# A change to a kernel

A Trainium2 kernel in raw Bass. Each change is traced through the code before it is run; then its result is given, and at the end why.

## The reference

~~~python
import numpy as np
import jax
import jax.numpy as jnp
def _softmax(x, axis=-1):
    return jax.nn.softmax(x, axis=axis)
def _gelu(x):
    return jax.nn.gelu(x, approximate=True)
def _silu(x):
    return jax.nn.silu(x)
def _sigmoid(x):
    return jax.nn.sigmoid(x)
def _layernorm(x, axis=-1, eps=1e-5):
    m = jnp.mean(x, axis=axis, keepdims=True)
    v = jnp.var(x, axis=axis, keepdims=True)
    return (x - m) / jnp.sqrt(v + eps)
def _scatter_add(tgt, idx, src, axis=0):
    return tgt.at[idx].add(src)
def _segment_sum(src, seg, n):
    return jax.ops.segment_sum(src, seg, n)
kernel_name = 'mk_adj_preln_d1_adj_256_5315cd'
def setup_inputs(seed: int = 0):
    np.random.seed(seed)
    _w = jnp.asarray
    def _rec_inputs():
        import jax
        import jax.numpy as jnp
        _gk = jax.random.key(seed)
        x = -0.0005207 + 1.001 * jax.random.normal(jax.random.fold_in(_gk, 1), (8192, 256), jnp.float32)
        _a = jax.random.bernoulli(jax.random.fold_in(_gk, 2), 0.00390625, (8192, 8192))
        adj = _a.astype(jnp.int32)
        return x, adj
    x, adj = _rec_inputs()
    def _L0_gnn_setup():
        import jax, jax.numpy as jnp
        import numpy as np
        N, F_IN, F_OUT = (8192, 256, 256)
        ALPHA = 0.2
        NEG = -9000000000000000.0
        key = jax.random.key(seed)
        k1, k2, k3, k4, k5 = jax.random.split(key, 5)
        h = jax.random.normal(k1, (N, F_IN), dtype=jnp.float32)
        adj = jax.random.randint(k2, (N, N), 0, 2, dtype=jnp.int32)
        W_w = jax.random.normal(k3, (F_IN, F_OUT), dtype=jnp.float32) / np.sqrt(F_IN)
        W_b = jax.random.normal(k4, (F_OUT,), dtype=jnp.float32) * 0.01
        a = jax.random.normal(k5, (2 * F_OUT, 1), dtype=jnp.float32) / np.sqrt(2 * F_OUT)
        return {'h': h, 'adj': adj, 'W_w': W_w, 'W_b': W_b, 'a': a}
    _L0_gnn_all = _L0_gnn_setup()
    _L0_gnn_in = {k: v for k, v in _L0_gnn_all.items() if k in ('W_w', 'W_b', 'a', )}
    del _L0_gnn_all
    return {
        "x": x,
        "adj": adj,
        "L0_gnn_W_w": _L0_gnn_in["W_w"],
        "L0_gnn_W_b": _L0_gnn_in["W_b"],
        "L0_gnn_a": _L0_gnn_in["a"],
    }
def reference(x, adj, L0_gnn_W_w, L0_gnn_W_b, L0_gnn_a):
    import jax
    import jax.numpy as jnp
    def _L0_gnn_ref(h, adj, W_w, W_b, a):
        import jax, jax.numpy as jnp
        import numpy as np
        N, F_IN, F_OUT = (8192, 256, 256)
        ALPHA = 0.2
        NEG = -9000000000000000.0
        Wh = h @ W_w + W_b
        a1 = a[:F_OUT, 0]
        a2 = a[F_OUT:, 0]
        e = jax.nn.leaky_relu((Wh @ a1)[:, None] + (Wh @ a2)[None, :], negative_slope=ALPHA)
        attention = jnp.where(adj > 0, e, NEG)
        attention = jax.nn.softmax(attention, axis=1)
        h_prime = attention @ Wh
        return h_prime
    h = jnp.maximum(_layernorm(x, axis=-1), 0.0)
    x = x + _L0_gnn_ref(h, adj, L0_gnn_W_w, L0_gnn_W_b, L0_gnn_a)
    return x
_drawn_inputs = setup_inputs
def setup_inputs(seed=0):
    import zlib
    import numpy as np
    out = dict(_drawn_inputs(seed))
    spreads = {}
    factors = {'L0_gnn_W_b': 6.633}
    for name, (base, spread) in spreads.items():
        noise = np.random.default_rng([zlib.crc32(name.encode()), seed]).standard_normal(out[name].shape)
        drawn = base * np.exp(spread * noise) if base else spread * noise
        out[name] = jnp.asarray(drawn.astype(out[name].dtype))
    for name, factor in factors.items():
        out[name] = (out[name] * factor).astype(out[name].dtype)
    return out
~~~

## The kernel

This version passes the check below. Parts that the changes do not touch are left out, as marked.

~~~python
import concourse.bass as bass
from concourse import mybir
from contextlib import ExitStack
F32 = mybir.dt.float32
F16 = mybir.dt.float16
BF16 = mybir.dt.bfloat16
I32 = mybir.dt.int32
ALU = mybir.AluOpType
ACT = mybir.ActivationFunctionType
AX = mybir.AxisListType
RMAX = bass.bass_isa.ReduceOp.max
RADD = bass.bass_isa.ReduceOp.add
P = 128
QP = 32
NQ = P // QP
SLOPE = 0.2
# ... lines 17 to 22 stand in the diff
    F2 = F + 2
    SLOT = F2
    JQ = N // NQ
    NB = JQ // QP
    G = 8
    NG = NB // G
    R = 2 * P
    NSB = N // R
    NR = N // P
    SQ = NSB // NQ
# ... lines 33 to 38 stand in the diff
    adj_v = adj.rearrange("(s q r) (a g j) -> s a g r q j", q=R // QP, r=QP, a=NQ, g=NG)
    srow = nc.dram_tensor("neg_s_rows", [NQ, SQ * R], F32)
    srow_by_block = srow.ap().rearrange("a (w i) -> (a w) i", w=SQ)
    ctx = ExitStack()
    with ctx:
        def sb(name, shape, dt):
            return ctx.enter_context(nc.sbuf_tensor(name, shape, dt))
        def sem(name):
            return ctx.enter_context(nc.semaphore(name))
        X = sb("X", [P, NB, 4 * SLOT], F16)
        Xp = X[:, :, :].rearrange("p b (k f) -> p b k f", k=4)
# ... lines 50 to 52 left out
        wh = Xw[:, :, F2:F2 + F]
        wh_one = Xw[:, :, F2:F2 + F1]
        s_in = Xw[:, :, F2 + F]
        t_in = Xw[:, :, F2 + F1]
        flat_hi_0 = sb("flat_hi_0", [P, AHEAD, F2], F16)
        def flat_hi(b, first=False):
            return flat_hi_0[:, b, 0:F1] if first else Xp[:, b - AHEAD, 3, 0:F1]
        nat = sb("adj_rows", [P, 2, R // QP, G * QP], I32)
        rows16 = sb("adj_rows16", [P, 2, 4, G * QP, 2], BF16)
        cols16 = sb("adj_cols16", [P, G, R], BF16)
        side = sb("side", [P, G, R], BF16)
        masks = sb("masks", [P, 4, 2, G, R], BF16)
        neg_s = sb("neg_s", [P, R], F32)
        neg_s_stage = sb("neg_s_stage", [P, R], F32)
        part = sb("part", [P, 2, 2, F1], F32)
        xres = sb("xres", [P, 2, F], F32)
        res = sb("res", [P, 2, F], F32)
        den = sb("den", [P, 4, 2], F32)
        sum_wh = sb("sum_wh", [P, F], F32)
        t_j = sb("t_j", [P, NB], F32)
# ... lines 73 to 81 stand in the diff
            for d in shape:
                size *= d
            v = free[:, at:at + size]
            if len(shape) == 2:
                v = v.rearrange("p (a b) -> p a b", a=shape[0])
# ... lines 87 to 115 stand in the diff
        ps_hT, ps_wh = ps[0:2], ps[2:4]
        s_par = sem("params_loaded")
        s_x = [sem(f"x_loaded{k}") for k in range(NB // XG)]
        s_nat = [sem(f"adj_loaded{k}") for k in range(2)]
        s_srow = sem("neg_s_rows_stored")
        s_stage = sem("neg_s_staged")
# ... lines 122 to 156 stand in the diff
        s_relu = sem("adj_read")
        s_cast = sem("adj_cast")
# ... lines 159 to 161 left out
        s_ns = sem("neg_s_ready")
        s_mul = sem("half_unit_multiplied")
        s_ev = [sem(f"acc{e}_evacuated") for e in range(2)]
# ... lines 165 to 169 left out
        def _(sp):
# ... lines 171 to 179 left out
            def load_adj(sblk, g):
                for q in range(NQ):
                    sp.dma_start(nat[QP * q:QP * (q + 1), g % 2, :, :], adj_v[sblk, q, g]).then_inc(s_nat[g % 2], 16)
            def stage_neg_s(sblk):
                sp.dma_start(neg_s_stage[:, :], srow_by_block[bass.ds(sblk, 1), :].broadcast_to([P, R])).then_inc(s_stage, 16)
            def load_xres(sblk):
                sp.dma_start(xres[:, :, :], x_rows[sblk]).then_inc(s_xres, 16)
            def store(sblk):
                sp.dma_start(out_rows[sblk], res[:, :, :]).then_inc(s_out, 16)
            for g in range(NG):
                if g >= 2:
# ... lines 191 to 200 stand in the diff
                for g in range(NG):
                    sp.wait_ge(s_relu, 2 * NG * s + 2 * (g - 1))
                    load_adj(s, g)
                    if g == 0:
                        sp.wait_ge(s_ns, s)
                        stage_neg_s(s)
                    if g == 5:
                        sp.wait_ge(s_res, s)
                        store(s - 1)
                sp.wait_ge(s_out, 16 * s)
                load_xres(s)
            sp.wait_ge(s_res, NSB)
            store(NSB - 1)
            sp.wait_ge(s_out, 16 * NSB)
        @block.gpsimd
        def _(pool):
            nc.gpsimd.memset(ident[:, :], 0.0).then_inc(s_ident, 1)
# ... lines 218 to 254 stand in the diff
                    act.wait_ge(s_ht, b - 1)
                nc.scalar.activation(h[:, k, :], x_in[:, b, :], ACT.Relu, scale=rstd[:, bass.ds(b, 1)],
                                     bias=shift[:, bass.ds(b, 1)]).then_inc(s_h, 1)
            def copy_hT(b, k, first):
                act.wait_ge(s_ht, b + 1)
# ... lines 260 to 287 stand in the diff
                    act.wait_ge(s_tr, n - 1)
                for e in range(2):
                    nc.scalar.activation(rows16[:, g % 2, :, :, e], nat[:, g % 2, 4 * e:4 * e + 4, :],
                                         ACT.Relu).then_inc(s_relu, 1)
# ... lines 292 to 337 stand in the diff
                    if g == 1:
                        evacuate(s - 1)
            evacuate(NSB - 1)
        @block.vector
        def _(dve):
            steps = [0]
            def step(ins):
# ... lines 345 to 350 stand in the diff
                    step(nc.vector.tensor_tensor_reduce(out=prod[:, :], in0=Wx[:, k, 0:F], in1=a_row[:, n, :],
                                                        scale=1.0, scalar=0.0, op0=ALU.mult, op1=ALU.add,
                                                        accum_out=Wx[:, k, F + n:F + n + 1]))
            for n in range(2):
# ... lines 355 to 365 stand in the diff
                cols = slice(k * XG, (k + 1) * XG)
                dve.wait_ge(s_bn, (k + 1) * XG)
                for n in range(XG):
# ... lines 369 to 376 stand in the diff
                dve.wait_ge(s_norm, k + 1)
# ... lines 378 to 449 stand in the diff
                dve.wait_ge(s_m, 2 * n)
                src = rows16[:, g % 2].rearrange("p q j e -> p q (j e)").bitcast(I32)
                nc.vector.transpose(cols16[:, :, :].rearrange("p b i -> p (b i)").bitcast(I32)
                                    .rearrange("p (b q r) -> p q b r", b=G, q=4),
                                    src.rearrange("p q (b c) -> p q b c", b=G)).then_inc(s_tr, 1)
                if not first_use:
                    dve.wait_ge(s_mul, 2 * n - 6)
                for b in range(G):
                    col = slice(g * G + b, g * G + b + 1)
                    ins = nc.vector.tensor_scalar(side[:, b, :], neg_s[:, :], t_j[:, col], p_j[:, col],
                                                  ALU.is_lt, ALU.mult)
                ins.then_inc(s_side, 1)
                dve.wait_ge(s_tr, n + 1)
                dve.wait_ge(s_side, n + 1)
# ... lines 464 to 470 stand in the diff
                dve.wait_ge(s_hi2, b + 1)
                dve.wait_ge(s_lo1, b + 1)
                nc.vector.scalar_tensor_tensor(out=Xp[:, b, 2, 0:F1], in0=wh_one[:, b, :], scalar=c_j[:, 1, bass.ds(b, 1)],
                                               in1=flat_hi(b, first), op0=ALU.mult, op1=ALU.subtract).then_inc(s_X, 1)
            def finish(sblk):
                base = EPI * sblk
                for e in range(2):
                    dve.wait_ge(s_ev[e], 2 * sblk + 4)
                total = part[:, :, 0, :]
                nc.vector.tensor_tensor(total, part[:, :, 0, :], part[:, :, 1, :], ALU.add).then_inc(s_epi, 1)
# ... lines 481 to 486 left out
                nc.vector.reciprocal(den[:, 2, :], den[:, 1, :]).then_inc(s_epi, 1)
                dve.wait_ge(s_epi, base + 4)
                nc.vector.tensor_tensor(den[:, 3, :], den[:, 0, :], den[:, 2, :], ALU.mult).then_inc(s_epi, 1)
                dve.wait_ge(s_xres, 16 * sblk + 16)
                for e in range(2):
                    ins = nc.vector.scalar_tensor_tensor(out=res[:, e, :], in0=part[:, e, 0, 0:F], scalar=den[:, 2, e:e + 1],
                                                         in1=xres[:, e, :], op0=ALU.mult, op1=ALU.add)
                ins.then_inc(s_epi, 1)
                dve.wait_ge(s_epi, base + 6)
                for e in range(2):
                    ins = nc.vector.scalar_tensor_tensor(out=res[:, e, :], in0=sum_wh[:, :], scalar=den[:, 3, e:e + 1],
# ... lines 498 to 520 stand in the diff
                    unit_masks(NG * s + g, g, False)
# ... lines 522 to 525 left out
        def _(pe):
            pe.wait_ge(s_ident, 2)
            def transpose_h(b, k, first):
                pe.wait_ge(s_h, b + 1)
                if not first:
                    pe.wait_ge(s_hT, b - 1)
                for c in range(KF):
                    ins = nc.tensor.transpose(ps_hT[k][:, c * P:(c + 1) * P], h[:, k, c * P:(c + 1) * P], ident[:, :])
                ins.then_inc(s_ht, 1)
            def project(b, k, first):
                pe.wait_ge(s_hT, b + 1)
                if not first:
                    pe.wait_ge(s_wh, b - 1)
                for c in range(KF):
# ... lines 540 to 575 stand in the diff
                for g in range(NG):
                    pe.wait_ge(s_m, 2 * (NG * s + g + 1 - NG))
                    pe.wait_ge(s_X, G * (g + 1))
                    for e in range(2):
                        if g == 0:
                            pe.wait_ge(s_ev[e], 2 * s)
                        for b in range(G):
                            for k in range(2):
                                lhsT = masks[:, g % 4, k, b, :].rearrange("p (i e) -> p e i", e=2)[:, e, :]
                                c = g * G + b
                                parts = [Xp[:, c, 0, 0:F1], Xp[:, c, 1, 0:F1]] if k == 0 else \
                                    [flat_hi(c, c < AHEAD), Xp[:, c, 2, 0:F1]]
                                for n, rhs in enumerate(parts):
                                    ins = nc.tensor.matmul(acc[e][k][:, 0:F1], lhsT, rhs, start=(c == 0 and n == 0),
# ... lines 590 to 606 left out
~~~

## The check

Each version is built for the chip and then run in the instruction-level simulator with its race detector on. The run must end, and the outputs must be finite and agree with the reference within bounds. A version can fail by a data race, a semaphore race, a deadlock, NaN or inf, wrong values, a read of memory that it has not written, or a refusal by the build. The simulator fills memory that was never written with NaN and refuses most reads of bytes that still belong to an earlier tile. The race detector takes semaphore waits and drains, with what follows from them, as order. Queue order serves between TensorE's matmuls and transposes, except in the row-tile case below; on another engine it does not order a compute instruction's write after an earlier compute instruction's read, whatever the distance. It also counts as data races, when nothing orders them, two engines on one PSUM bank and 32-partition quadrant, reads included; two matmuls from different row tiles of one tiling mode into one bank and quadrant; and two Pool instructions in which different Q7 cores both read or both write the same 16 partitions, the cores being counted from each operand's start partition. A wait on an engine's compute instruction covers its earlier compute instructions. Most reads of SBUF or PSUM bytes last written under another tensor's name are refused, padding included.

## Change 1, to the kernel above

~~~diff
--- before.py
+++ after.py
@@ -17,6 +17,15 @@
 EPS = 1e-5
 EXPONENT = 0x7F800000
 HEADROOM = 2.0 ** 11
+def walk(eng, lo, hi, cuts, body):
+    edges = [lo] + [c for c in sorted(set(cuts)) if lo < c < hi] + [hi]
+    for at, until in zip(edges, edges[1:]):
+        yield at
+        if until - at == 1:
+            body(at, at)
+        else:
+            with eng.Fori(at, until) as pair:
+                body(pair, at)
 def gat_layer(nc, x, adj, W_w, W_b, a, out):
     N, F = x.shape
     F1 = F + 1
@@ -33,6 +42,11 @@
     KF = F // P
     XG = 16
     AHEAD = 3
+    NP = NB // 2
+    NK = NB // XG
+    GP = XG // 2
+    LAG = GP + 2
+    FIRSTS = [LAG, LAG + 1, LAG + 2]
     x_cols = x.rearrange("(a b c) f -> a c b f", a=NQ, b=NB)
     x_rows = x.rearrange("(s e m) f -> s m e f", e=2, m=P)
     out_rows = out.rearrange("(s e m) f -> s m e f", e=2, m=P)
@@ -73,9 +87,14 @@
         p_j = sb("p_j", [P, NB], F32)
         c_j = sb("c_j", [P, 2, NB], F32)
         uv = sb("uv", [P, 2, NR], F32)
-        ext = sb("ext", [P, 2], F32)
-        top = sb("top", [P, 2], F32)
+        ext = sb("ext", [P, 1], F32)
+        top = sb("top", [P, 1], F32)
         sc = sb("sc", [P, 12], F32)
+        power = sb("power", [P, XG + 2], F32)
+        sq = sc[:, 2:4]
+        norm_w, norm_wa2 = sc[:, 2:3], sc[:, 3:4]
+        wh_bound, x_bound, half_scale = sc[:, 4:5], sc[:, 6:7], sc[:, 7:8]
+        reach, t_min = sc[:, 5:6], sc[:, 8:9]
         free = masks[:, :, :, :, :].rearrange("p n k b r -> p (n k b r)").bitcast(F32)
         def carve(at, *shape):
             size = 1
@@ -87,29 +106,32 @@
             if len(shape) == 3:
                 v = v.rearrange("p (a b c) -> p a b c", a=shape[0], b=shape[1])
             return v, at + size
-        w_max = 4 * 2 * G * R // 2
+        SLOTW = 2 * G * R // 2
         a_row, at = carve(0, 2, F)
         prod, at = carve(at, F)
-        h, at = carve(at, 2, F)
-        hT, at = carve(at, 2, F)
         st, at = carve(at, XG, 6)
-        guard, at = carve(at, 2, NR)
         mv, at = carve(at, XG, 2)
         rstd, at = carve(at, NB)
         shift, at = carve(at, NB)
-        wh_sum, at = carve(at, 2, F)
-        ones, at = carve(at, P)
-        srow_sb, at = carve(at, SQ * R)
-        diag, at = carve(at, SQ * R)
         Wx, at = carve(at, KF, F2)
         bias, at = carve(at, F2)
-        ident, at = carve(at, P)
-        quad, at = carve(at, NQ)
         t_c, at = carve(at, NB)
         neg_sj, at = carve(at, NB)
         two_over_p, at = carve(at, NB)
+        assert at <= SLOTW
+        h, at = carve(SLOTW, 2, F)
+        hT, at = carve(at, 2, F)
+        ident, at = carve(at, P)
+        wh_sum, at = carve(at, 2, F)
+        ones, at = carve(at, P)
+        guard, at = carve(at, 2, NR)
         s_i, at = carve(at, NR)
-        assert at <= w_max, (at, w_max)
+        quad, at = carve(at, NQ)
+        assert at <= 2 * SLOTW
+        diag, at = carve(2 * SLOTW, SQ * R)
+        wsq, _ = carve(2 * SLOTW, KF, F2)
+        srow_sb, at = carve(3 * SLOTW, SQ * R)
+        assert at <= 4 * SLOTW
         acc = [[ctx.enter_context(nc.psum_tensor(f"acc{e}{k}", [P, 512], F32)) for k in range(2)]
                for e in range(2)]
         ps = [ctx.enter_context(nc.psum_tensor(f"ps{i}", [P, 512], F32)) for i in range(4)]
@@ -122,35 +144,39 @@
         s_xres = sem("xres_loaded")
         s_out = sem("out_stored")
         s_ident = sem("ident_step")
-        s_wsq = sem("w_squares_in_partition")
-        s_wsq_all = sem("w_squares_summed")
-        s_wnorm = sem("w_norm_ready")
+        s_wsq = sem("w_squares_ready")
+        s_wsq_ps = sem("w_squares_in_psum")
+        s_wsq_f = sem("w_squares_scaled")
+        s_wnorm = sem("w_norms_ready")
+        s_bound = sem("t_bound_ready")
+        s_reach = sem("reach_ready")
+        s_wsum_ps = sem("sum_wh_in_psum")
+        s_wsum = sem("sum_wh_ready")
+        s_ns0_ps = sem("first_neg_s_in_psum")
+        s_ext = sem("extremes_ready")
+        s_top = sem("extremes_of_all_ready")
+        s_uvx = sem("row_exponents_ready")
+        s_uv = sem("row_factors_ready")
+        s_chain = sem("vector_chain")
+        s_bn = sem("bn_step")
         s_var = sem("variance_ready")
-        s_std = sem("std_ready")
+        s_rstd = sem("rstd_ready")
         s_norm = sem("norm_factors_ready")
         s_diag = sem("diag_ready")
         s_srow_ps = sem("neg_s_rows_in_psum")
         s_scol_ps = sem("neg_s_columns_in_psum")
-        s_wsum_ps = sem("sum_wh_in_psum")
         s_srow_sb = sem("neg_s_rows_ready")
         s_si = sem("s_i_ready")
-        s_wsum = sem("sum_wh_ready")
-        s_ext = sem("extremes_ready")
-        s_top = sem("extremes_of_all_ready")
-        s_dt = sem("t_centred")
+        s_dt = sem("t_shifted")
         s_exp = sem("column_exps_ready")
-        s_uvx = sem("row_exponents_ready")
-        s_uv = sem("row_factors_ready")
         s_c = sem("column_factors_ready")
-        s_chain = sem("vector_chain")
-        s_bn = sem("bn_step")
         s_h = sem("h_ready")
         s_ht = sem("h_transposed")
         s_hT = sem("hT_ready")
         s_whp = sem("wh_in_psum")
         s_wh = sem("wh_ready")
         s_sum = sem("wh_summed")
-        s_hi1 = sem("steep_hi_ready")
+        s_hi1 = [sem(f"steep_hi_ready{k}") for k in range(2)]
         s_hi2 = sem("flat_hi_ready")
         s_lo1 = sem("steep_lo_ready")
         s_X = sem("X_ready")
@@ -191,10 +217,9 @@
                     sp.wait_ge(s_relu, 2 * (g - 1))
                 load_adj(0, g)
                 if g == 1:
-                    sp.wait_ge(s_srow_sb, 1)
+                    sp.wait_ge(s_srow_sb, NK)
                     sp.dma_start(srow.ap(), srow_sb[0:NQ, :]).then_inc(s_srow, 16)
                     sp.wait_ge(s_srow, 16)
-                    stage_neg_s(0)
                 if g == 6:
                     load_xres(0)
             with sp.Fori(1, NSB) as s:
@@ -218,37 +243,42 @@
             pool.wait_ge(s_ident, 1)
             nc.gpsimd.affine_select(out=ident[:, :], in_=ident[:, :], compare_op=ALU.not_equal, fill=1.0, base=0,
                                     pattern=[[-1, P]], channel_multiplier=1).then_inc(s_ident, 1)
-            pool.wait_ge(s_wsq, 1)
-            nc.gpsimd.partition_all_reduce(sc[:, 1:2], sc[:, 0:1], P, RADD).then_inc(s_wsq_all, 1)
-            def add_wh(b, k, first):
-                pool.wait_ge(s_wh, b + 1)
-                if first:
-                    nc.gpsimd.tensor_copy(wh_sum[:, k, :], wh[:, b, :]).then_inc(s_sum, 1)
-                else:
-                    pool.wait_ge(s_sum, b - 1)
-                    nc.gpsimd.tensor_tensor(wh_sum[:, k, :], wh_sum[:, k, :], wh[:, b, :], ALU.add).then_inc(s_sum, 1)
-            for k in range(2):
-                add_wh(k, k, True)
-            with pool.Fori(1, NB // 2) as pair:
-                for k in range(2):
-                    add_wh(2 * pair + k, k, False)
-            pool.wait_ge(s_ext, 1)
-            nc.gpsimd.partition_all_reduce(top[:, :], ext[:, :], P, RMAX).then_inc(s_top, 1)
-            pool.wait_ge(s_c, 1)
-            for b in range(NB):
-                nc.gpsimd.tensor_scalar(Xp[:, b, 0, 0:F1], wh_one[:, b, :], c_j[:, 0, b:b + 1], None,
-                                        ALU.mult).then_inc(s_hi1, 1)
+            nc.gpsimd.memset(power[:, 0:XG], -0.5).then_inc(s_ident, 1)
+            nc.gpsimd.memset(power[:, XG:XG + 2], 0.5).then_inc(s_ident, 1)
+            pool.wait_ge(s_ident, 4)
+            pool.wait_ge(s_wsq_f, 1)
+            nc.gpsimd.tensor_tensor(sq, sq, power[:, XG:XG + 2], ALU.pow).then_inc(s_wnorm, 1)
+            def root(k):
+                pool.wait_ge(s_var, k + 1)
+                v = rstd[:, k * XG:(k + 1) * XG]
+                nc.gpsimd.tensor_tensor(v, v, power[:, 0:XG], ALU.pow).then_inc(s_rstd, 1)
+            root(0)
+            for pair in range(NP + LAG):
+                if pair % GP == GP // 2 and pair < NP - GP:
+                    root(pair // GP + 1)
+                if pair < NP:
+                    for k in range(2):
+                        b = 2 * pair + k
+                        pool.wait_ge(s_wh, b + 1)
+                        if pair == 0:
+                            nc.gpsimd.tensor_copy(wh_sum[:, k, :], wh[:, b, :]).then_inc(s_sum, 1)
+                        else:
+                            pool.wait_ge(s_sum, b - 1)
+                            nc.gpsimd.tensor_tensor(wh_sum[:, k, :], wh_sum[:, k, :], wh[:, b, :], ALU.add).then_inc(s_sum, 1)
+                if pair == NP + 1:
+                    pool.wait_ge(s_ext, 1)
+                    nc.gpsimd.partition_all_reduce(top[:, :], ext[:, :], P, RMAX).then_inc(s_top, 1)
+                if pair >= LAG:
+                    b = 2 * (pair - LAG) + 1
+                    pool.wait_ge(s_c, b // XG + 1)
+                    nc.gpsimd.tensor_scalar(Xp[:, b, 0, 0:F1], wh_one[:, b, :], c_j[:, 0, b:b + 1], None,
+                                            ALU.mult).then_inc(s_hi1[1], 1)
         @block.scalar
         def _(act):
-            act.wait_ge(s_par, 16 * (KF + 3))
-            nc.scalar.activation(xres[:, :, :], Wx[:, :, 0:F], ACT.Square, accum_out=sc[:, 0:1]).then_inc(s_wsq, 1)
-            act.wait_ge(s_wsq_all, 1)
-            nc.scalar.activation(sc[:, 2:3], sc[:, 1:2], ACT.Sqrt, scale=float(F)).then_inc(s_wnorm, 1)
-            def std(k):
-                act.wait_ge(s_var, k + 1)
-                v = rstd[:, k * XG:(k + 1) * XG]
-                nc.scalar.activation(v, v, ACT.Sqrt).then_inc(s_std, 1)
-            std(0)
+            act.wait_ge(s_chain, 1 + 2 * KF)
+            nc.scalar.activation(wsq, Wx, ACT.Square).then_inc(s_wsq, 1)
+            act.wait_ge(s_wnorm, 1)
+            nc.scalar.activation(reach, norm_wa2, ACT.Exp, scale=2.0 * SLOPE).then_inc(s_reach, 1)
             act.wait_ge(s_norm, 1)
             def normalise(b, k, first):
                 if not first:
@@ -260,28 +290,33 @@
                 if not first:
                     act.wait_ge(s_whp, b - 1)
                 nc.scalar.copy(hT[:, k, :], ps_hT[k][:, 0:F]).then_inc(s_hT, 1)
-            normalise(0, 0, True)
-            normalise(1, 1, True)
-            copy_hT(0, 0, True)
-            normalise(2, 0, False)
-            copy_hT(1, 1, True)
-            def pairs(lo, hi):
-                with act.Fori(lo, hi) as pair:
-                    for k in range(2):
-                        normalise(2 * pair + k + 1, (k + 1) % 2, False)
-                        copy_hT(2 * pair + k, k, False)
-            at_pair = 1
-            for k in range(1, NB // XG):
-                turn = k * XG // 2
-                pairs(at_pair, turn - 2)
-                std(k)
-                pairs(turn - 2, turn - 1)
-                act.wait_ge(s_norm, k + 1)
-                at_pair = turn - 1
-            pairs(at_pair, NB // 2 - 1)
-            normalise(NB - 1, 1, False)
-            copy_hT(NB - 2, 0, False)
-            copy_hT(NB - 1, 1, False)
+            def exps(k):
+                act.wait_ge(s_dt, k + 1)
+                cols = slice(k * XG, (k + 1) * XG)
+                nc.scalar.activation(c_j[:, 0, cols], t_c[:, cols], ACT.Exp)
+                nc.scalar.activation(c_j[:, 1, cols], t_c[:, cols], ACT.Exp, scale=SLOPE)
+                nc.scalar.activation(p_j[:, cols], t_c[:, cols], ACT.Exp, scale=1.0 - SLOPE).then_inc(s_exp, 1)
+            def copy_s(k):
+                act.wait_ge(s_srow_ps, k + 1)
+                nc.scalar.copy(srow_sb[0:NQ, 512 * k:512 * (k + 1)], acc[1][0][0:NQ, :]).then_inc(s_srow_sb, 1)
+                if k == 0:
+                    act.wait_ge(s_ns0_ps, 1)
+                    nc.scalar.copy(neg_s[:, :], acc[1][1][:, 0:R]).then_inc(s_ns, 1)
+                if k == NK - 1:
+                    act.wait_ge(s_scol_ps, NK)
+                    s_cols = acc[0][0][:, 0:NR].rearrange("p (w e a) -> p a w e", e=2, a=NQ)
+                    for q in range(NQ):
+                        nc.scalar.mul(s_i[:, q * 2 * SQ:(q + 1) * 2 * SQ].rearrange("p (w e) -> p w e", e=2),
+                                      s_cols[:, q, :, :], -1.0).then_inc(s_si, 1)
+            def high_parts(q, at):
+                nc.scalar.mul(Xp[:, 2 * q, 0, 0:F1], wh_one[:, 2 * q, :],
+                              c_j[:, 0, bass.ds(2 * q, 1)]).then_inc(s_hi1[0], 1)
+                for k in range(2):
+                    b = 2 * q + k
+                    first = 2 * at + k < AHEAD
+                    if not first:
+                        act.wait_ge(s_X, b - AHEAD + 1)
+                    nc.scalar.mul(flat_hi(b, first), wh_one[:, b, :], c_j[:, 1, bass.ds(b, 1)]).then_inc(s_hi2, 1)
             def cast(n, g, first):
                 act.wait_ge(s_nat[g % 2], NQ * 8 * n + NQ * 8 * (2 - g % 2))
                 if not first:
@@ -292,46 +327,47 @@
                 act.wait_ge(s_relu, 2 * n + 2)
                 flat = rows16[:, g % 2].rearrange("p q j e -> p (q j e)")
                 nc.scalar.sign(flat, flat).then_inc(s_cast, 1)
-            act.wait_ge(s_srow_ps, 1)
-            for k in range(4):
-                ins = nc.scalar.copy(srow_sb[0:NQ, 512 * k:512 * (k + 1)], ps[k][0:NQ, :])
-            ins.then_inc(s_srow_sb, 1)
-            act.wait_ge(s_scol_ps, 1)
-            s_cols = acc[0][0][:, 0:NR].rearrange("p (w e a) -> p a w e", e=2, a=NQ)
-            for q in range(NQ):
-                ins = nc.scalar.mul(s_i[:, q * 2 * SQ:(q + 1) * 2 * SQ].rearrange("p (w e) -> p w e", e=2),
-                                    s_cols[:, q, :, :], -1.0)
-            ins.then_inc(s_si, 1)
-            act.wait_ge(s_wsum_ps, 1)
-            nc.scalar.copy(sum_wh[:, :], acc[0][1][:, 0:F]).then_inc(s_wsum, 1)
-            act.wait_ge(s_dt, 1)
-            nc.scalar.activation(c_j[:, 0, :], t_c[:, :], ACT.Exp)
-            nc.scalar.activation(c_j[:, 1, :], t_c[:, :], ACT.Exp, scale=SLOPE)
-            nc.scalar.activation(p_j[:, :], t_c[:, :], ACT.Exp, scale=1.0 - SLOPE)
-            nc.scalar.activation(sc[:, 6:7], sc[:, 5:6], ACT.Exp, scale=SLOPE).then_inc(s_exp, 1)
-            act.wait_ge(s_uvx, 1)
-            nc.scalar.activation(uv[:, :, :], uv[:, :, :], ACT.Exp).then_inc(s_uv, 1)
-            for g in range(2):
-                cast(g, g, True)
-            act.wait_ge(s_c, 1)
-            def high_part(b, first):
-                if not first:
-                    act.wait_ge(s_X, b - AHEAD + 1)
-                nc.scalar.mul(flat_hi(b, first), wh_one[:, b, :], c_j[:, 1, bass.ds(b, 1)]).then_inc(s_hi2, 1)
+            def turn(pair, at):
+                if at < NP:
+                    for k in range(2):
+                        if at + k < NP:
+                            normalise(2 * pair + k + 1, (k + 1) % 2, at == 0 and k == 0)
+                        copy_hT(2 * pair + k, k, at == 0)
+                if at >= LAG:
+                    high_parts(pair - LAG, at - LAG)
+            normalise(0, 0, True)
+            cuts = [1, NP - 1, NP, LAG + 4, NP + 4, NP + 7] + FIRSTS
+            for k in range(NK):
+                cuts += [k * GP - 1, (k + 1) * GP + 1, (k + 1) * GP + 2, (k + 1) * GP + 3]
+            for at in walk(act, 0, NP + LAG, cuts, turn):
+                k, due = at // GP, at % GP
+                if due == GP - 1 and k + 1 < NK:
+                    act.wait_ge(s_norm, k + 2)
+                if due == 1 and 1 <= k:
+                    exps(k - 1)
+                if due == 2 and 1 <= k:
+                    act.wait_ge(s_c, k)
+                if due == 3 and 1 <= k:
+                    copy_s(k - 1)
+                if at == LAG + 4:
+                    cast(0, 0, True)
+                    cast(1, 1, True)
+                if at == NP + 4:
+                    act.wait_ge(s_wsum_ps, 1)
+                    nc.scalar.copy(sum_wh[:, :], acc[0][1][:, 0:F]).then_inc(s_wsum, 1)
+                    act.wait_ge(s_uvx, 1)
+                    nc.scalar.activation(uv[:, :, :], uv[:, :, :], ACT.Exp).then_inc(s_uv, 1)
+                    cast(2, 2, False)
+                if at == NP + 7:
+                    cast(3, 3, False)
             def evacuate(sblk):
                 for e in range(2):
                     act.wait_ge(s_mul, 2 * NG * sblk + 2 * NG - 1 + e)
                     for k in range(2):
                         nc.scalar.mul(part[:, e, k, :], acc[e][k][:, 0:F1],
                                       uv[:, k, bass.ds(2 * sblk + e, 1)]).then_inc(s_ev[e], 1)
-            for g in range(NG):
-                if g == 0:
-                    for b in range(AHEAD + 1):
-                        high_part(b, b < AHEAD)
-                with act.Fori(g * G if g else AHEAD + 1, (g + 1) * G) as b:
-                    high_part(b, False)
-                if g + 2 < NG:
-                    cast(g + 2, g + 2, False)
+            for g in range(4, NG):
+                cast(g, g, False)
             with act.Fori(1, NSB) as s:
                 for g in range(NG):
                     cast(NG * s + g, g, False)
@@ -345,6 +381,7 @@
                 steps[0] += 1
                 ins.then_inc(s_chain, 1)
                 dve.wait_ge(s_chain, steps[0])
+            step(nc.vector.memset(ones, 1.0))
             dve.wait_ge(s_par, 16 * (KF + 3))
             for k in range(KF):
                 for n in range(2):
@@ -355,11 +392,18 @@
                 step(nc.vector.tensor_tensor_reduce(out=prod[:, :], in0=bias[:, 0:F], in1=a_row[:, n, :],
                                                     scale=1.0, scalar=0.0, op0=ALU.mult, op1=ALU.add,
                                                     accum_out=bias[:, F + n:F + n + 1]))
-            step(nc.vector.memset(ones[:, :], 1.0))
-            step(nc.vector.tensor_reduce(sc[:, 3:4], bias[:, 0:F], AX.X, ALU.max, apply_absolute_value=True))
+            step(nc.vector.tensor_reduce(wh_bound, bias[:, 0:F], AX.X, ALU.max, apply_absolute_value=True))
             step(nc.vector.memset(quad[:, :], 0.0))
             for q in range(NQ):
                 step(nc.vector.memset(quad[QP * q:QP * (q + 1), q:q + 1], 1.0))
+            dve.wait_ge(s_ident, 2)
+            for q in range(NQ):
+                step(nc.vector.tensor_copy(prod[QP * q:QP * (q + 1), 0:QP],
+                                           ident[QP * q:QP * (q + 1), QP * q:QP * (q + 1)]))
+            dve.wait_ge(s_wsq_ps, 1)
+            step(nc.vector.tensor_reduce(sq[:, 0:1], ps_wh[1][:, 0:F], AX.X, ALU.max))
+            step(nc.vector.tensor_copy(sq[:, 1:2], ps_wh[1][:, F + 1:F2]))
+            nc.vector.tensor_scalar(sq, sq, float(F), None, ALU.mult).then_inc(s_wsq_f, 1)
             def stats(b, n):
                 nc.vector.bn_stats(st[:, n, :], x_in[:, b, :]).then_inc(s_bn, 1)
             def norm(k):
@@ -369,8 +413,7 @@
                     ins = nc.vector.bn_aggr(mv[:, n, :], st[:, n, :])
                 step(ins)
                 nc.vector.tensor_scalar(rstd[:, cols], mv[:, :, 1], EPS, None, ALU.add).then_inc(s_var, 1)
-                dve.wait_ge(s_std, k + 1)
-                step(nc.vector.reciprocal(rstd[:, cols], rstd[:, cols]))
+                dve.wait_ge(s_rstd, k + 1)
                 ins = nc.vector.scalar_tensor_tensor(out=shift[:, cols], in0=mv[:, :, 0], scalar=-1.0, in1=rstd[:, cols],
                                                      op0=ALU.mult, op1=ALU.mult)
                 ins.then_inc(s_norm, 1)
@@ -378,72 +421,42 @@
             def add_bias(b, k):
                 dve.wait_ge(s_whp, b + 1)
                 nc.vector.tensor_tensor(wh_s_t[:, b, :], ps_wh[k][:, 0:F2], bias[:, :], ALU.add).then_inc(s_wh, 1)
-            dve.wait_ge(s_x[0], 16 * NQ)
-            for n in range(XG):
-                stats(n, n)
-            norm(0)
-            for k in range(NB // XG):
-                first, half, last = k * XG // 2, (2 * k + 1) * XG // 4, (k + 1) * XG // 2
-                more = k + 1 < NB // XG
-                if more:
-                    dve.wait_ge(s_x[k + 1], 16 * NQ)
-                for pair in range(first, half):
-                    for n in range(2):
-                        add_bias(2 * pair + n, n)
-                    if more:
-                        for n in range(4 * (pair - first), 4 * (pair - first) + 4):
-                            stats((k + 1) * XG + n, n)
-                if more:
-                    norm(k + 1)
-                with dve.Fori(half, last) as pair:
-                    for n in range(2):
-                        add_bias(2 * pair + n, n)
-            dve.wait_ge(s_wh, NB)
-            step(nc.vector.tensor_scalar(neg_sj[:, :], s_in, -1.0, None, ALU.mult))
-            step(nc.vector.tensor_copy(t_j[:, :], t_in))
-            dve.wait_ge(s_ident, 2)
-            for q in range(NQ):
-                step(nc.vector.tensor_copy(prod[QP * q:QP * (q + 1), 0:QP],
-                                           ident[QP * q:QP * (q + 1), QP * q:QP * (q + 1)]))
             dg = diag.rearrange("p (w q r e) -> p w q r e", w=SQ, q=4, e=2)
-            ns = neg_sj[:, :].rearrange("p (w e q) -> p w q e", w=SQ, e=2)
-            for w in range(SQ):
-                ins = nc.vector.tensor_tensor(dg[:, w], prod[:, 0:QP].unsqueeze(1).unsqueeze(3).broadcast_to([P, 4, QP, 2]),
-                                              ns[:, w].unsqueeze(2).broadcast_to([P, 4, QP, 2]), ALU.mult)
-            ins.then_inc(s_diag, 1)
-            nc.vector.tensor_reduce(ext[:, 0:1], t_j[:, :], AX.X, ALU.max)
-            step(nc.vector.tensor_reduce(sc[:, 4:5], t_j[:, :], AX.X, ALU.min))
-            nc.vector.tensor_scalar(ext[:, 1:2], sc[:, 4:5], -1.0, None, ALU.mult).then_inc(s_ext, 1)
-            step(nc.vector.memset(s_in, 1.0))
-            dve.wait_ge(s_wnorm, 1)
-            step(nc.vector.tensor_scalar(sc[:, 3:4], sc[:, 3:4], sc[:, 2:3], 1.0, ALU.add, ALU.max))
-            dve.wait_ge(s_top, 1)
-            step(nc.vector.tensor_scalar(sc[:, 9:10], top[:, 1:2], -1.0, None, ALU.mult))
-            step(nc.vector.tensor_scalar(sc[:, 5:6], top[:, 0:1], top[:, 1:2], None, ALU.add))
-            nc.vector.tensor_scalar(t_c[:, :], t_j[:, :], sc[:, 9:10], None, ALU.subtract).then_inc(s_dt, 1)
-            dve.wait_ge(s_si, 1)
-            step(nc.vector.tensor_scalar(guard[:, 0, :], s_i[:, :], top[:, 0:1], None, ALU.add))
-            step(nc.vector.scalar_tensor_tensor(out=guard[:, 1, :], in0=guard[:, 0, :], scalar=SLOPE, in1=guard[:, 0, :],
-                                                op0=ALU.mult, op1=ALU.max))
-            step(nc.vector.tensor_scalar(s_i[:, :], s_i[:, :], sc[:, 9:10], None, ALU.add))
-            step(nc.vector.scalar_tensor_tensor(out=uv[:, 0, :], in0=s_i[:, :], scalar=1.0, in1=guard[:, 1, :],
-                                                op0=ALU.mult, op1=ALU.subtract))
-            nc.vector.scalar_tensor_tensor(out=uv[:, 1, :], in0=s_i[:, :], scalar=SLOPE, in1=guard[:, 1, :],
-                                           op0=ALU.mult, op1=ALU.subtract).then_inc(s_uvx, 1)
-            dve.wait_ge(s_exp, 1)
-            step(nc.vector.tensor_scalar(p_j[:, :], p_j[:, :], 1.0, None, ALU.max))
-            step(nc.vector.tensor_scalar(p_j[:, :].bitcast(I32), p_j[:, :].bitcast(I32), EXPONENT, None, ALU.bitwise_and))
-            step(nc.vector.tensor_scalar(two_over_p[:, :].bitcast(I32), p_j[:, :].bitcast(I32), EXPONENT, None, ALU.bitwise_xor))
-            step(nc.vector.tensor_scalar(sc[:, 7:8], sc[:, 6:7], sc[:, 3:4], None, ALU.mult))
-            step(nc.vector.tensor_scalar(sc[:, 8:9].bitcast(I32), sc[:, 7:8].bitcast(I32), EXPONENT, EXPONENT,
-                                         ALU.bitwise_and, ALU.bitwise_xor))
-            step(nc.vector.tensor_scalar(sc[:, 8:9], sc[:, 8:9], HEADROOM, None, ALU.mult))
-            step(nc.vector.tensor_scalar(c_j[:, 1, :], c_j[:, 1, :], sc[:, 8:9], 2.0, ALU.mult, ALU.mult))
-            nc.vector.scalar_tensor_tensor(out=c_j[:, 0, :], in0=c_j[:, 0, :], scalar=sc[:, 8:9],
-                                           in1=two_over_p[:, :], op0=ALU.mult, op1=ALU.mult).then_inc(s_c, 1)
-            dve.wait_ge(s_uv, 1)
-            dve.wait_ge(s_wsum, 1)
-            dve.wait_ge(s_srow, 16)
+            ns = neg_sj.rearrange("p (w e q) -> p w q e", w=SQ, e=2)
+            def shift_t(k):
+                cols = slice(k * XG, (k + 1) * XG)
+                dve.wait_ge(s_wh, (k + 1) * XG)
+                step(nc.vector.tensor_copy(t_j[:, cols], t_in[:, cols]))
+                nc.vector.tensor_scalar(t_c[:, cols], t_j[:, cols], t_min, None, ALU.subtract).then_inc(s_dt, 1)
+                step(nc.vector.tensor_scalar(neg_sj[:, cols], s_in[:, cols], -1.0, None, ALU.mult))
+                step(nc.vector.memset(s_in[:, cols], 1.0))
+                for w in range(k * SQ // NK, (k + 1) * SQ // NK):
+                    ins = nc.vector.tensor_tensor(dg[:, w], prod[:, 0:QP].unsqueeze(1).unsqueeze(3).broadcast_to([P, 4, QP, 2]),
+                                                  ns[:, w].unsqueeze(2).broadcast_to([P, 4, QP, 2]), ALU.mult)
+                ins.then_inc(s_diag, 1)
+            def column_factors(k):
+                cols = slice(k * XG, (k + 1) * XG)
+                p, ip = p_j[:, cols], two_over_p[:, cols]
+                dve.wait_ge(s_exp, k + 1)
+                step(nc.vector.tensor_scalar(p, p, 1.0, None, ALU.max))
+                step(nc.vector.tensor_scalar(p.bitcast(I32), p.bitcast(I32), EXPONENT, None, ALU.bitwise_and))
+                step(nc.vector.tensor_scalar(ip.bitcast(I32), p.bitcast(I32), EXPONENT, None, ALU.bitwise_xor))
+                step(nc.vector.tensor_scalar(c_j[:, 1, cols], c_j[:, 1, cols], half_scale, 2.0, ALU.mult, ALU.mult))
+                nc.vector.scalar_tensor_tensor(out=c_j[:, 0, cols], in0=c_j[:, 0, cols], scalar=half_scale,
+                                               in1=ip, op0=ALU.mult, op1=ALU.mult).then_inc(s_c, 1)
+            def row_exponents():
+                dve.wait_ge(s_top, 1)
+                dve.wait_ge(s_si, NQ)
+                step(nc.vector.tensor_scalar(guard[:, 0, :], s_i, top[:, 0:1], None, ALU.add))
+                step(nc.vector.scalar_tensor_tensor(out=guard[:, 1, :], in0=guard[:, 0, :], scalar=SLOPE,
+                                                    in1=guard[:, 0, :], op0=ALU.mult, op1=ALU.max))
+                step(nc.vector.tensor_scalar(s_i, s_i, t_min, None, ALU.add))
+                step(nc.vector.scalar_tensor_tensor(out=uv[:, 0, :], in0=s_i, scalar=1.0, in1=guard[:, 1, :],
+                                                    op0=ALU.mult, op1=ALU.subtract))
+                ins = nc.vector.scalar_tensor_tensor(out=uv[:, 1, :], in0=s_i, scalar=SLOPE, in1=guard[:, 1, :],
+                                                     op0=ALU.mult, op1=ALU.subtract)
+                ins.then_inc(s_uvx, 1)
+                dve.wait_ge(s_uvx, 1)
             def unit_masks(n, g, first_use):
                 slot = g % 4
                 dve.wait_ge(s_cast, n + 1)
@@ -464,7 +477,6 @@
                 nc.vector.tensor_tensor(masks[:, slot, 0], side[:, :, :], cols16[:, :, :], ALU.mult).then_inc(s_m, 1)
                 nc.vector.tensor_tensor(masks[:, slot, 1], cols16[:, :, :], side[:, :, :], ALU.is_gt).then_inc(s_m, 1)
             def steep_low(b):
-                dve.wait_ge(s_hi1, b + 1)
                 nc.vector.scalar_tensor_tensor(out=Xp[:, b, 1, 0:F1], in0=wh_one[:, b, :], scalar=c_j[:, 0, bass.ds(b, 1)],
                                                in1=Xp[:, b, 0, 0:F1], op0=ALU.mult, op1=ALU.subtract).then_inc(s_lo1, 1)
             def flat_low(b, first):
@@ -498,23 +510,66 @@
                                                          in1=res[:, e, :], op0=ALU.mult, op1=ALU.add)
                     ins.then_inc(s_epi if e == 0 else s_res, 1)
             def spread_neg_s(sblk):
-                dve.wait_ge(s_stage, 16 * sblk + 16)
+                dve.wait_ge(s_stage, 16 * sblk)
                 nc.vector.tensor_copy(neg_s[:, :], neg_s_stage[:, :]).then_inc(s_ns, 1)
                 dve.wait_ge(s_ns, sblk + 1)
-            spread_neg_s(0)
-            for g in range(NG):
-                unit_masks(g, g, g < 4)
-                if g == 0:
-                    for b in range(0, AHEAD + 1, 2):
-                        for k in range(2):
-                            steep_low(b + k)
-                        for k in range(2):
-                            flat_low(b + k, b + k < AHEAD)
-                with dve.Fori(g * G // 2 if g else (AHEAD + 1) // 2, (g + 1) * G // 2) as pair:
-                    for k in range(2):
-                        steep_low(2 * pair + k)
-                    for k in range(2):
-                        flat_low(2 * pair + k, False)
+            def turn(pair, at):
+                k = at // GP
+                if at < NP:
+                    for n in range(2):
+                        add_bias(2 * pair + n, n)
+                if at % GP < GP // 2 and k + 1 < NK:
+                    for n in range(4):
+                        stats(4 * pair - k * XG + XG + n, 4 * pair - 2 * k * XG + n)
+                if at >= LAG:
+                    q = pair - LAG
+                    for n in range(2):
+                        dve.wait_ge(s_hi1[n], q + 1)
+                        steep_low(2 * q + n)
+                    for n in range(2):
+                        flat_low(2 * q + n, 2 * (at - LAG) + n < AHEAD)
+            dve.wait_ge(s_x[0], 16 * NQ)
+            for n in range(XG):
+                stats(n, n)
+            norm(0)
+            dve.wait_ge(s_wnorm, 1)
+            step(nc.vector.tensor_scalar(wh_bound, wh_bound, norm_w, 1.0, ALU.add, ALU.max))
+            step(nc.vector.tensor_scalar(t_min, bias[:, F + 1:F2], norm_wa2, None, ALU.subtract))
+            dve.wait_ge(s_reach, 1)
+            step(nc.vector.tensor_scalar(x_bound, reach, wh_bound, None, ALU.mult))
+            step(nc.vector.tensor_scalar(half_scale.bitcast(I32), x_bound.bitcast(I32), EXPONENT, EXPONENT,
+                                         ALU.bitwise_and, ALU.bitwise_xor))
+            step(nc.vector.tensor_scalar(half_scale, half_scale, HEADROOM, None, ALU.mult))
+            cuts = [NP, NP + 4, NP + 7] + FIRSTS
+            for k in range(NK):
+                cuts += [k * GP, k * GP + GP // 2, (k + 1) * GP, (k + 1) * GP + 2]
+            for at in walk(dve, 0, NP + LAG, cuts, turn):
+                k, due = at // GP, at % GP
+                if due == GP // 2 and k + 1 < NK:
+                    norm(k + 1)
+                if due == 0 and k >= 1:
+                    shift_t(k - 1)
+                if due == 0 and k + 1 < NK:
+                    dve.wait_ge(s_x[k + 1], 16 * NQ)
+                if due == 2 and k >= 1:
+                    column_factors(k - 1)
+                if at == NP:
+                    nc.vector.tensor_reduce(ext[:, 0:1], t_j[:, :], AX.X, ALU.max).then_inc(s_ext, 1)
+                if at == NP + 2:
+                    dve.wait_ge(s_diag, NK)
+                    dve.wait_ge(s_c, NK)
+                    dve.wait_ge(s_ns, 1)
+                    unit_masks(0, 0, True)
+                if at == NP + 4:
+                    row_exponents()
+                    dve.wait_ge(s_wsum_ps, 1)
+                    unit_masks(1, 1, True)
+                if at == NP + 7:
+                    unit_masks(2, 2, True)
+            dve.wait_ge(s_srow, 16)
+            unit_masks(3, 3, True)
+            for g in range(4, NG):
+                unit_masks(g, g, False)
             with dve.Fori(1, NSB) as s:
                 spread_neg_s(s)
                 for g in range(NG):
@@ -540,36 +595,44 @@
                     ins = nc.tensor.matmul(ps_wh[k][:, 0:F2], hT[:, k, c * P:(c + 1) * P], Wx[:, c, :],
                                            start=(c == 0), stop=(c == KF - 1))
                 ins.then_inc(s_whp, 1)
+            dg = diag.rearrange("p (w i e) -> p w e i", w=SQ, e=2)
+            def spread_s(k):
+                pe.wait_ge(s_diag, k + 1)
+                if k >= 1:
+                    pe.wait_ge(s_srow_sb, k)
+                nc.tensor.matmul(acc[1][0][0:NQ, :], quad, diag[:, 512 * k:512 * (k + 1)],
+                                 start=True, stop=True).then_inc(s_srow_ps, 1)
+                if k == 0:
+                    nc.tensor.matmul(acc[1][1][:, 0:R], ones[0:QP, :], diag[0:QP, 0:R],
+                                     start=True, stop=True).then_inc(s_ns0_ps, 1)
+                for w in range(k * SQ // NK, (k + 1) * SQ // NK):
+                    for e in range(2):
+                        at = (2 * w + e) * NQ
+                        ins = nc.tensor.matmul(acc[0][0][:, at:at + NQ], dg[:, w, e, :], quad, start=True, stop=True)
+                ins.then_inc(s_scol_ps, 1)
+            def turn(pair, at):
+                for k in range(2):
+                    if at + k < NP:
+                        transpose_h(2 * pair + k + 1, (k + 1) % 2, at == 0 and k == 0)
+                    project(2 * pair + k, k, at == 0)
+            pe.wait_ge(s_wsq, 1)
+            for c in range(KF):
+                ins = nc.tensor.matmul(ps_wh[1][:, 0:F2], ones, wsq[:, c, :], start=(c == 0), stop=(c == KF - 1))
+            ins.then_inc(s_wsq_ps, 1)
+            pe.wait_ge(s_wnorm, 1)
             transpose_h(0, 0, True)
-            transpose_h(1, 1, True)
-            project(0, 0, True)
-            transpose_h(2, 0, False)
-            project(1, 1, True)
-            with pe.Fori(1, NB // 2 - 1) as pair:
-                for k in range(2):
-                    transpose_h(2 * pair + k + 1, (k + 1) % 2, False)
-                    project(2 * pair + k, k, False)
-            transpose_h(NB - 1, 1, False)
-            project(NB - 2, 0, False)
-            project(NB - 1, 1, False)
-            pe.wait_ge(s_diag, 1)
-            pe.wait_ge(s_hT, NB)
-            pe.wait_ge(s_wh, NB)
-            for k in range(4):
-                ins = nc.tensor.matmul(ps[k][0:NQ, :], quad[:, :], diag[:, 512 * k:512 * (k + 1)], start=True, stop=True)
-            ins.then_inc(s_srow_ps, 1)
-            dg = diag.rearrange("p (w i e) -> p w e i", w=SQ, e=2)
-            for w in range(SQ):
-                for e in range(2):
-                    at = (2 * w + e) * NQ
-                    ins = nc.tensor.matmul(acc[0][0][:, at:at + NQ], dg[:, w, e, :], quad[:, :], start=True, stop=True)
-            ins.then_inc(s_scol_ps, 1)
+            cuts = [1, NP - 1] + [(k + 1) * GP + 1 for k in range(NK)]
+            for at in walk(pe, 0, NP, cuts, turn):
+                if at % GP == 1 and at > GP:
+                    spread_s(at // GP - 1)
+            spread_s(NK - 1)
             pe.wait_ge(s_sum, NB)
             for k in range(2):
                 ins = nc.tensor.matmul(acc[0][1][:, 0:F], ones[:, :], wh_sum[:, k, :], start=(k == 0), stop=(k == 1))
             ins.then_inc(s_wsum_ps, 1)
-            pe.wait_ge(s_si, 1)
+            pe.wait_ge(s_si, NQ)
             pe.wait_ge(s_wsum, 1)
+            pe.wait_ge(s_srow_sb, NK)
             for e in range(2):
                 pe.sem_inc(s_ev[e], 2)
             with pe.Fori(1, NSB + 1) as s:
~~~

### Trace

1. Hunks in order.
- `walk`: yields each edge; runs the body directly for a length-1 segment, otherwise in a `Fori`.
- Constants: NP=32, NK=4, GP=8, LAG=10, FIRSTS=10,11,12.
- `ext`/`top` shrink to [P,1]; `power` and `sc` views are new. Scratch is re-carved by mask slot; `wsq` aliases `diag`.
- Semaphores: many new ones; `s_hi1` becomes two.
- SP: waits `s_srow_sb` NK, drops `stage_neg_s(0)`.
- Pool: `pow` roots, interleaved sums, odd high parts.
- ACT: per-group exps, copies, high parts, casts.
- DVE: bound-based `t_min`, per-group `shift_t` and `column_factors`, masks moved earlier.
- PE: norm matmul, `spread_s` per group.

2. Carving, in fp32 words, with SLOTW=2·8·256/2=2048. Slot 0: 512+256+96+32+64+64+516+258+64·3=1990. Slot 1: 512+512+128+512+128+128+64+4=1988. `diag` and `srow_sb` take 2048 each. All asserts hold. Net SBUF growth is `power`, 72 bytes less a few.

3. Startup chain. `step(memset ones)` plus 2·KF reductions gives chain 5, and ACT waits `1 + 2 * KF`=5, so Wx with both extra columns is written. ACT squares into `wsq`; PE waits `s_wsq`, sums over partitions into `ps_wh[1]`. DVE waits `s_wsq_ps`, reads with steps, increments `s_wsq_f`. Pool waits that and `s_ident` 4, then takes the root. PE overwrites `ps_wh[1]` only after `s_wnorm`, so there is no bank conflict. `s_ident` readers at 2 come after the affine_select, since the Pool increments follow in its own order.

4. Is `ALU.pow` on Pool legal? Operands are SBUF fp32, [P,2] and [P,16] against matching `power` slices, both memset before `s_ident` 4. The Trainium skill does not say anything against it, nor does it list pow. Some doubt stays.

5. Is the new bound sound? A normalised row has squared norm at most F, and ReLU only lowers it. So t ≥ b·a2 − sqrt(F)·|W a2|, which is `t_min`, and t_c lies in 0 to about 22.6. exp(0.8·22.6) is near 2^26, exact as a power of two in bf16. With reach≈92 and wh bound≈18.6, x_bound is near 1700. Its exponent part is 1024, the xor gives 2^-9, and times 2048 gives half_scale 4. Worst high part: 4·4096·2=32768, below fp16's maximum. `t_min` is used consistently in `t_c` and in `s_i`, while `guard` still uses the true maximum. Values hold.

6. `walk` edges on DVE: 0,4,8,10,11,12,16,18,20,24,26,28,32,34,36,39. norm(1..3) run at 4,12,20. shift_t(0..3) run at 8,16,24,32, and column_factors at 10,18,26,34. No yield occurs at 40. Stats run in segments starting 0,8,10,11,16,18: pair 0 gives b=16, slot 0; pair 8 gives b=32, slot 32−32=0; pair 11 ends at slot 15. Correct.
ACT yields: 7,15,23 wait `s_norm` before normalise(16,32,48); exps at 9,17,25,33; `s_c` at 10,18,26,34; copy_s at 11,19,27,35; 14, 36 and 39 carry casts. The cut at 31 protects `at + k < NP`. PE: 9,17,25 call spread_s(0,1,2), then spread_s(3).

7. Deadlock by hand around trip 10. DVE column_factors(0) waits `s_exp` 1 from ACT 9, which needs `s_dt` from DVE 8. ACT turn 8 needs only PE work whose `s_wh` waits are met by DVE turns up to 8. ACT turn 10 passes `s_c` 1, does its hT copies, then high_parts(0). Pool pair 10 needs `s_wh` 22, incremented early in DVE turn 10, ahead of its `s_hi1` waits. Pool root(2) at pair 12 needs `s_var` 3 from DVE 12, and DVE turn 11 needs only Pool pair 11. The order is acyclic. For q=5, ACT waits `s_X` 8 and then 9; DVE turn 14 supplies 10.

8. The tail. SP after adj 1 waits `s_srow_sb` 4, reached at ACT 35; casts 0 and 1 at 14 use the loads already issued. cast(2) at 36 needs adj 2, issued after that, and `s_tr` 1 from DVE 34, which depends on nothing at ACT 36. ACT 36 waits `s_uvx` from DVE 36, whose `s_si` comes from ACT 35. cast(3) at 39 needs `s_tr` 2 from DVE 36; unit_masks(2) needs `s_cast` 3 from ACT 36. All resolve.

9. Overwriting wh: `flat_low` writes Xp[b,2] over wh[b]. Its readers are Pool's sum, both high parts and steep_low. `dve.wait_ge(s_hi1[n], q + 1)` for n=1 covers the earlier Pool sums; `s_hi2` and `s_lo1` cover the rest. flat_hi(b) into block b−3 waits `s_X` b−2. It touches half of t_in there, already copied to `t_j`. The line defining `x_in` is left out; if slots 0 and 1 hold x, the high parts follow normalise through `s_ht` on ACT and through `s_wh` on Pool. The first flags (b=0,1,2) fall in length-1 segments 10 and 11.

10. Mask slots over scratch. Slot 0 at 34: `s_exp` 4, `s_diag` 4, `s_c` 4 and earlier `s_wh` 64 cover t_c, neg_sj, prod, two_over_p, bias and Wx. Slot 1 at 36: `s_uvx` covers guard and s_i, and `s_wsum_ps` covers ones, wh_sum, ident and quad. Slot 2 is covered by that same later PE instruction. Slot 3 waits `s_srow` 16.

11. PSUM: acc[1][0] alternates by `s_srow_ps` and `s_srow_sb`. acc[1][1] is read in copy_s(0) and rewritten only after PE's `s_srow_sb` NK. acc[0][0] is read once after `s_scol_ps` 4, and its start flags clear bits, not data. The first neg_s uses diag[0:32,0:256], the a=0,w=0 row, equal to the dropped DMA. `s_stage` now waits 16·sblk, matching one fewer load.

12. The removed `dve.wait_ge(s_uv, 1)`: is the uv Exp ordered before evacuate reads it on ACT? cast(2) follows it on ACT; DVE waits `s_cast` 3, then `s_m`, PE, `s_mul` and evacuate. Covered. sum_wh likewise, by `s_wsum` and `s_ev`.

13. Pool's all-reduce at pair 33 has no wait before the next Pool tensor_scalar, but the bytes differ and all operands start at partition 0, so cores match. DVE waits `s_top`.

14. Weighing: no fault was found. The riskiest new access is slot 1's mask write over ones and wh_sum, closed by `dve.wait_ge(s_wsum_ps, 1)` before `unit_masks(1, 1, True)`. The remaining doubt is Pool `pow`. The forecast is that the version passes.

Verdict before the run: it passes the check (chance of passing: 82 in 100).

### Result

The version passed the check.

## Why change 1 passed

A near version failed with a data race:

~~~text
RaceCondition: Single-core race (core 0)
READ(power) without proper synchronization with prior op WRITE(power) which is Pool instruction #9, but this READ is only synchronized with Pool instructions through #7.
Prior Instruction I-337 :  PL Memset out=[dt.float32@power_set+16:[[18, 128], [1, 2]]] mode=Const constant=1056964608  update:S[ident_step]++1
Current Instruction I-339 :  PL TensorTensor wait:S[w_squares_scaled]>=1 out=[dt.float32@sc_set+2:[[12, 128], [1, 2]]] in=[dt.float32@sc_set+2:[[12, 128], [1, 2]], dt.float32@power_set+16:[[18, 128], [1, 2]]] op=AluOpType.pow  update:S[w_norms_ready]++1
~~~

From that version to this one:

~~~diff
--- before.py
+++ after.py
@@ -246,4 +246,5 @@
             nc.gpsimd.memset(power[:, 0:XG], -0.5).then_inc(s_ident, 1)
             nc.gpsimd.memset(power[:, XG:XG + 2], 0.5).then_inc(s_ident, 1)
+            pool.wait_ge(s_ident, 4)
             pool.wait_ge(s_wsq_f, 1)
             nc.gpsimd.tensor_tensor(sq, sq, power[:, XG:XG + 2], ALU.pow).then_inc(s_wnorm, 1)
~~~

The near version broke at the new constant operand of the Pool `pow`. `power` is written by two Pool memsets, and Pool then reads it in `nc.gpsimd.tensor_tensor(sq, sq, power[:, XG:XG + 2], ALU.pow)`. The version is kept right by `pool.wait_ge(s_ident, 4)`. `ident_step` rises once each for the ident memset, the `affine_select` and the two `power` memsets, so 4 means all have completed.

The near version lacks only that line. Its other wait, `pool.wait_ge(s_wsq_f, 1)`, follows a DVE chain that had itself waited `s_ident` at 2, which reaches no further than the `affine_select`. The message agrees with this: the read in I-339 is synchronized through Pool instruction #7, while the memset I-337 is #9. The same added wait also covers the `power[:, 0:XG]` memset that `root` reads.

The deciding rule comes from the message: Pool program order alone does not order this read after the write. The GPSIMD page says completion does not hold back the next Pool instruction, but its measured stale read is for partitions that a different core wrote. Here the memset and the `pow` both start at partition 0, so each core reads what it wrote itself. Harm on a chip from the missing wait is not run.

The trace in hindsight. The forecast was right. Step 4 decides the tested point: both `power` slices are "memset before `s_ident` 4". It is brief, and step 14 ranks the slot 1 mask write as riskier instead. Recounted and agreeing are the carve totals 1990 and 1988, chain 5, the DVE, ACT and PE edges, `s_wh` 22, `s_X` 8, 9 and 10, and half_scale 4.

The result settles step 4's doubt on Pool `pow` for the build and simulator only. Step 9 rests on the left-out lines for `x_in`.

To carry over. When a change adds a constant that one Pool instruction writes and a later one reads, count the semaphore value that the write itself raises and find a wait for it. A wait on another engine's chain covers only the Pool instructions which that chain had waited for and, where those are compute instructions or drains, the Pool compute instructions before them.
